# A change to a kernel

A Trainium2 kernel in raw Bass. Each change is traced through the code before it is run; then its result is given, and at the end why.

## The inputs

From the reference program:

~~~python
kernel_name = 'mk_perceiver_d1_seqx_r2_0c1513'
~~~

The reference program's inputs, by name, type and shape:

~~~text
x: float32 [16, 64, 512]
ctx_1024: float32 [16, 512, 512]
L0_xattn_Wq: float32 [512, 512]
L0_xattn_bq: float32 [512]
L0_xattn_Wk: float32 [512, 512]
L0_xattn_bk: float32 [512]
L0_xattn_Wv: float32 [512, 512]
L0_xattn_bv: float32 [512]
L0_xattn_Wo: float32 [512, 512]
L0_xattn_bo: float32 [512]
L0_attn_Wqkvg: float32 [2048, 512]
L0_attn_bqkvg: float32 [2048]
L0_attn_wave_frequency: float32 [16]
L0_attn_wave_damping: float32 [16]
L0_attn_wave_phase: float32 [16]
L0_attn_field_coupling: float32 [16, 16]
L0_attn_Wout: float32 [512, 512]
L0_attn_bout: float32 [512]
L0_ffn_W1: float32 [2048, 512]
L0_ffn_b1: float32 [2048]
L0_ffn_W2: float32 [512, 2048]
L0_ffn_b2: float32 [512]
~~~

## The kernel

This version passes the check below. Parts that the changes do not touch are left out, as marked.

~~~python
from contextlib import ExitStack
from concourse import bass, mybir
F32 = mybir.dt.float32
F32R = mybir.dt.float32r
I8 = mybir.dt.int8
ALU = mybir.AluOpType
ACT = mybir.ActivationFunctionType
AX = mybir.AxisListType
P = 128
B, T, D = 16, 64, 512
S = 512
SC = S // P
# ... lines 13 to 18 left out
NT = B * T // P
DC = D // P
FC = FF // P
# ... lines 22 to 33 left out
def perceiver_kernel(nc, x, ctx, wq, wk, wv, woT, bo, wgT, bg, freq, damp, phase, coup, woutT, bout, w1T, w2T, b2,
                     small, out):
    st = ExitStack()
    with st:
# ... lines 38 to 60 left out
        def f(ap):
            return ap.bitcast(F32)
# ... lines 63 to 73 left out
        mix_hi = sb("mix_hi", [P, P], F32R)
        mix_lo = sb("mix_lo", [P, P], F32R)
        ident = sb("ident", [P, P])
        ones = sb("ones", [P, 1])
# ... lines 78 to 86 left out
        b1c = sb("b1c", [P, FC])
        bqg = sb("bqg", [P, 2, DC])
# ... lines 89 to 97 left out
        wabs = sb("wabs", [P, 8])
        winv = sb("winv", [P, 4])
# ... lines 100 to 126 left out
        ((wvo_hi, wvo_lo, s_t, work, prob, at, amsb, amt_hi, amt_lo, wab_late),
# ... lines 128 to 130 left out
         (wab, turns, sum_k, sum_q, bias_x, sum_p)) = region(
# ... lines 132 to 141 left out
            [("wab", [P, 3, FF], F32), ("turns", [P, H, CT], F32), ("sum_k", [P, D], F32), ("sum_q", [P, D], F32),
             ("bias_x", [P, D], F32), ("sum_p", [P, D // 2], F32)])
        bank = [st.enter_context(nc.psum_tensor(f"bank{n}", [P, 512], F32)) for n in range(8)]
        small_in, bo_in, wo_in, wv_in = map(sem, ("small_in", "bo_in", "wo_in", "wv_in"))
        wst_in = [sem(f"wst_in{n}") for n in range(3)]
        wab_in = [sem(f"wab_in{n}") for n in range(3)]
# ... lines 148 to 154 left out
        consts, par_in, tpos_ok = sem("consts"), sem("par_in"), sem("tpos_ok")
# ... lines 156 to 159 left out
        sums_ok, sumq_ok, qbias_ps, qbias_ok, u_ps, ctok_sum, ctok_ok, xbias_ps, xbias_ok, xres_ok = map(sem, (
            "sums_ok", "sumq_ok", "qbias_ps", "qbias_ok", "u_ps", "ctok_sum", "ctok_ok", "xbias_ps", "xbias_ok",
            "xres_ok"))
        abs_ok, abssum_ps, scale_ok, scaled_ok, tern_ok, lag_turned, late_in = map(sem, (
            "abs_ok", "abssum_ps", "scale_ok", "scaled_ok", "tern_ok", "lag_turned", "late_in"))
# ... lines 165 to 171 left out
        prob_turned, at_ok, am_ps, am_ok, amt_ps, amt_hi_ok, amt_lo_ok, att_ps, x1_ok = map(sem, (
            "prob_turned", "at_ok", "am_ps", "am_ok", "amt_ps", "amt_hi_ok", "amt_lo_ok",
            "att_ps", "x1_ok"))
# ... lines 175 to 215 left out
        def w_chunk(k):
            q = k % 4
            return rows(w1T)[:, q, :] if k < 4 else rows(w2T)[:, 4 * q:4 * q + 4, :]
        def w_place(k, at):
            return at if k < 4 else at.rearrange("p (c n) -> p c n", c=4)
# ... lines 221 to 229 left out
            return 4 + t if t < 4 else t - 2
        def first_xn(t):
            return xn6[:, t, :] if t < NT - 2 else xn[:, t - NT + 2, :]
        lags = nc.dram_tensor("lags", (2, H, 2 * T), F32, kind="Internal").ap()
        def wvo_bank(d):
            return bank[(4, 5, 6, 4)[d]]
        def ctx_bank(j):
            return bank[(0, 1, 3, 5)[j]]
        def wst_tile(k):
            return wst2[:, k % 3, :] if k % 3 < 2 else wst[:, 3, :]
        block = st.enter_context(nc.Block())
        @block.sync
        def _(sp):
            def first_loads(o):
                sp.dma_start(wqraw[:, o, :], rows(wq)[:, o, :]).then_inc(wqk_in[o], 16)
                sp.dma_start(wkraw[:, o, :], rows(wk)[:, o, :]).then_inc(wqk_in[o], 16)
                if o == 0:
                    sp.dma_start(cols[:, :, :], small[0]).then_inc(small_in, 16)
                    for n, a in enumerate((freq, damp, phase)):
                        sp.dma_start(wpar[:, n, :], a.partition_broadcast(P)).then_inc(par_in, 16)
# ... lines 250 to 258 stand in the diff
                first_loads(o)
            for k in range(3):
                abs_load(k)
            sp.dma_start(woraw[:, :, :], rows(woT)).then_inc(wo_in, 16)
            sp.dma_start(bias_x[:, :], bo.partition_broadcast(P)).then_inc(bo_in, 16)
            def raw_load(i):
                both = ctx[2 * i:2 * i + 2].rearrange("b (m j) e -> j (b m) e", j=BLK)
                for g in (0, 2, 1, 3):
                    sp.dma_start(raw_pair(i)[BLK * g:BLK * g + BLK, :, :],
                                 both[:, :, 2 * BLK * g:2 * BLK * g + 2 * BLK]).then_inc(raw_in[i % 2], 16)
            def ctx_load(b):
                sp.dma_start(ctx_tile(b), rows(ctx[b])).then_inc(ctx_in[b % 6], 16)
            ctx_load(0)
# ... lines 272 to 279 stand in the diff
            sp.dma_start(b1c[:, :], small[1]).then_inc(small_in, 16)
            sp.dma_start(bqg[:, :, :], small[2]).then_inc(small_in, 16)
            for i in range(2, NT):
                sp.wait_ge(block_ok, DC * (i - 1))
                raw_load(i)
                if i == 2:
                    sp.wait_ge(ctok_ok, 1)
                    sp.wait_ge(mix_ok, 1)
                    sp.wait_ge(norm_ok, 1)
                else:
                    sp.wait_ge(am_ps, i - 2)
                ctx_load(2 * i)
                ctx_load(2 * i + 1)
                if i == 3:
                    sp.wait_ge(lag_ok, 2)
                    sp.wait_ge(tpos_ok, 5)
                    for m, part in enumerate((lag_hi, lag_lo)):
                        sp.dma_start(lags[m, :, T:2 * T], lag_none[0:H, :]).then_inc(lag_put, 16)
                        sp.dma_start(lags[m, :, 0:T], f(part[0:H, :])).then_inc(lag_put, 16)
            for n in range(4):
                if n == 0:
                    sp.wait_ge(block_ok, DC * (NT - 1))
                elif n == 1:
                    sp.wait_ge(am_ps, NT - 2)
                elif n == 3:
                    sp.wait_ge(block_ok, DC * NT)
                sp.dma_start(wg_tile(n), rows(wgT[n])).then_inc(wg_in[n], 16)
            sp.wait_ge(abs_ok, 2 * DC)
            sp.dma_start(bkb[:, :], bg[0].partition_broadcast(P)).then_inc(kvb_in, 16)
            sp.dma_start(bvb[:, :], bg[1].partition_broadcast(P)).then_inc(kvb_in, 16)
            sp.dma_start(bias_o[:, :], bout.partition_broadcast(P)).then_inc(bout_in, 16)
            for k in range(2 * DC):
                if k < 3:
                    sp.wait_ge(wg_lo_ok[k + 1], DC)
                else:
                    sp.wait_ge(tern_ok, k - 2)
                ternary_load(k)
            sp.wait_ge(v_ps, NT)
            sp.wait_ge(lag_put, 64)
            for m, part in enumerate((toe_hi, toe_lo)):
                shifted = bass.AP(tensor=lags.tensor, offset=m * H * 2 * T, ap=[[1, T], [2 * T, H], [1, T]])
                for q in range(2):
                    sp.dma_start(f(part[q * T:q * T + T, :, (1 - q) * T:(1 - q) * T + T]),
                                 shifted).then_inc(toe_in, 16)
            sp.wait_ge(tern_ok, 2 * DC)
            sp.dma_start(woutraw[:, :, :], rows(woutT)).then_inc(wout_in, 16)
            sp.wait_ge(conv_ps, H)
            sp.dma_start(bias_2[:, :], b2.partition_broadcast(P)).then_inc(b2_in, 16)
            for t in range(NT):
                sp.wait_ge(final_ok, t + 1)
                sp.dma_start(out_v[:, t, :], resid[:, t, :]).then_inc(stored, 16)
            sp.wait_ge(stored, 16 * NT)
        @block.gpsimd
        def _(pool):
            steps = [0]
            def link(ins):
# ... lines 336 to 348 stand in the diff
            pool.wait_ge(tpos_ok, 2)
            pool.iota(tpos[:, NC:CT], pattern=[[1, 1]], base=T - 1, channel_multiplier=-1,
                      allow_small_or_imprecise_dtypes=True).then_inc(tpos_ok, 1)
            def bc(row):
                return row.unsqueeze(2).to_broadcast([P, H, CT])
            pool.wait_ge(tpos_ok, 3)
            pool.tensor_scalar(tpos[:, :], tpos[:, :], 0.0, None, ALU.max).then_inc(tpos_ok, 1)
            pool.wait_ge(tpos_ok, 4)
            pool.wait_ge(par_in, 64)
            link(pool.tensor_tensor(targ[:, :, :], bc(wpar[:, 0, :]), tpos[:, :].unsqueeze(1).to_broadcast([P, H, CT]),
                                    ALU.mult))
            pool.tensor_tensor(targ[:, :, :], targ[:, :, :], bc(wpar[:, 2, :]), ALU.add).then_inc(tpos_ok, 1)
            def rstd(n):
                pool.wait_ge(ln_var, n + 1)
                pool.tensor_tensor(ln_rs[:, n:n + 1], ln_ve[:, n:n + 1], neg_half[:, :], ALU.pow).then_inc(ln_rstd, 1)
                pool.wait_ge(ln_rstd, 2 * n + 1)
                pool.tensor_scalar(ln_nb[:, n:n + 1], ln_mv[:, n, 0:1], ln_rs[:, n:n + 1], -1.0, ALU.mult,
                                   ALU.mult).then_inc(ln_rstd, 1)
            for t in range(NT):
                rstd(t)
            def attn_bias(t):
                pool.wait_ge(xbias_ok, 1)
# ... lines 371 to 414 left out
        def _(act):
# ... lines 416 to 430 left out
                act.activation(in_blocks(m1_hi[:, e, 0:D // 2]), blocks_first(bank[e][:, 0:D // 2]),
                               ACT.Copy).then_inc(m1_hi_ok, 1)
                act.activation(m1_hi[:, e, D // 2:D], bank[e][:, D // 2:D], ACT.Copy).then_inc(m1_hi_ok, 1)
            def wvo_hi_part(d):
                act.wait_ge(wvo_ps, d + 1)
                act.activation(wvo_hi[:, d, :], wvo_bank(d)[:, :], ACT.Copy).then_inc(wvo_hi_ok, 1)
            def first_tiles(ts):
                for t in ts:
                    ln_apply(t, t, first_xn(t))
            def first_xt(ts):
                for t in ts:
                    xt_part(t, t, turn_bank(t))
            def q_part(n):
                d, h = q_piece(n)
                act.wait_ge(q_ps, n + 1)
                act.activation(qT[:, d, half(h)], q_bank(n)[:, :], ACT.Identity, bias=qbias[:, d:d + 1],
                               scale=1.0).then_inc(q_ok, 1)
            first_tiles((0, 1, 2, 3, 4, 5))
            first_xt((0, 1, 2, 3))
            first_tiles((6, 7))
# ... lines 451 to 458 stand in the diff
            first_xt((6, 7))
            act.wait_ge(qbias_ok, 1)
            q_part(0)
            abs_part(1)
            q_part(1)
            abs_part(2)
            act.wait_ge(sumq_ok, DC)
            q_part(2)
            q_part(3)
# ... lines 468 to 474 stand in the diff
            q_part(6)
            q_part(7)
            def split_hi(n, hi, a, b):
                act.wait_ge(wg_in[n], 16)
                act.activation(hi[:, a:b, :], wg_tile(n)[:, a:b, :], ACT.Copy).then_inc(wg_hi_ok[n], b - a)
            def mt_part(i, j):
                act.wait_ge(ctx_turned, DC * i + j + 1)
                if i or j >= 2:
                    act.wait_ge(scored, DC * i + 2 * (j // 2) - 1)
                act.activation(mt[:, j % 2, :], ctx_bank(j)[:, :], ACT.Copy).then_inc(mt_ok, 1)
            def scores_part(p):
                act.wait_ge(scored, DC * (p + 1))
                if p:
                    act.wait_ge(exp_ok, p)
                    act.wait_ge(topk, 8 * p - 6)
                else:
                    act.wait_ge(ctok_ok, 1)
                act.activation(s_t[:, :], bank[2][:, :], ACT.Identity, bias=ctok[:, p:p + 1],
                               scale=1.0).then_inc(scores_ok, 1)
            def keep_exp(p):
# ... lines 495 to 497 left out
                act.activation(prob[:, :], s_t[:, :], ACT.Exp, bias=nmax[:, :], scale=SCALE).then_inc(exp_ok, 1)
            def at_part(p):
                act.wait_ge(prob_turned, p + 1)
                if p:
                    act.wait_ge(am_ps, p)
                act.activation(at[:, :, :, :], bank[4][:, :].rearrange("p (c b n) -> p b c n", c=SC, b=2),
                               ACT.Copy).then_inc(at_ok, 1)
            def am_part(p):
                act.wait_ge(am_ps, p + 1)
                if p:
                    act.wait_ge(amt_ps, p)
                act.activation(amsb[:, :], bank[5][:, :], ACT.Copy).then_inc(am_ok, 1)
            def amt_hi_part(p):
                act.wait_ge(amt_ps, p + 1)
                if p:
                    act.wait_ge(att_ps, p)
                act.activation(amt_hi[:, :], bank[7][:, :], ACT.Copy).then_inc(amt_hi_ok, 1)
            def ln2_apply(t):
                if t == 7:
                    act.wait_ge(xres_ok, NT)
                elif t:
# ... lines 519 to 534 stand in the diff
                if i >= 2:
                    am_part(i - 2)
                mt_part(i, 0)
                mt_part(i, 1)
                if i >= 2:
                    amt_hi_part(i - 2)
                if i >= 3:
# ... lines 542 to 551 stand in the diff
                if i == NT - 1:
                    split_hi(0, wk_hi, 0, DC)
                if i >= 1:
                    at_part(i - 1)
                if i >= 2:
                    ln2_apply(i - 2)
                scores_part(i)
# ... lines 559 to 568 stand in the diff
            amt_hi_part(6)
            split_hi(1, wv_hi, DC // 2, DC)
            at_part(7)
            act.wait_ge(scored, DC * NT)
            split_hi(2, wgq_hi, 0, DC)
            split_hi(3, wgg_hi, 0, DC)
            am_part(7)
            amt_hi_part(7)
            ln2_apply(6)
            xt_part(NT + 6, 6, ln2_bank(6))
            ln2_apply(7)
            def scale_part(k):
                act.wait_ge(scale_ok, 1)
                act.wait_ge(wst_in[k % 3], 16 * (k // 3 + 1))
                v = wst_tile(k)
                act.activation(v, v, ACT.Copy, scale=winv[:, 2 + k // 4:3 + k // 4]).then_inc(scaled_ok, 1)
            for t in range(NT):
                act.wait_ge(kb_ok, t + 1)
                if t >= 2:
                    act.wait_ge(dep_lo_ok, t - 1)
                if t < 2:
# ... lines 590 to 600 left out
            act.wait_ge(small_in, 48)
            for n in range(2 * DC):
# ... lines 603 to 606 left out
                act.activation(qfT[:, c, tokens], bank[4 + n % 4][:, :], ACT.Relu, bias=bqg[:, 0, c:c + 1],
# ... lines 608 to 612 left out
                act.activation(xn[:, n % 2, :], bank[4 + n % 4][:, :], ACT.Exp, bias=bqg[:, 0, c:c + 1],
# ... lines 614 to 624 left out
            for n in range(2 * DC + 1):
                if n < 2 * DC:
# ... lines 627 to 630 left out
                    act.activation(gate[:, n % 2, :], bank[6 + n % 2][:, :], ACT.Sigmoid, bias=bqg[:, 1, c:c + 1],
# ... lines 632 to 646 left out
                if n == 2 * DC - 1:
                    act.wait_ge(rinv_ok, NT)
                    act.activation(rsum[:, :], ones[:, :], ACT.Gelu)
# ... lines 650 to 655 left out
            for n in range(2 * FC):
# ... lines 657 to 661 left out
                act.activation(g32[:, n % 2, :], bank[n % 2][:, :], ACT.Gelu, bias=b1c[:, n % FC:n % FC + 1],
# ... lines 663 to 666 left out
        def _(dve):
            steps = [0]
            def link(ins):
                steps[0] += 1
                ins.then_inc(dve_step, 1)
                dve.wait_ge(dve_step, steps[0])
            def bc(row, n):
                return row.unsqueeze(2).to_broadcast([P, H, n])
# ... lines 675 to 712 left out
            dve.wait_ge(small_in, 16)
            link(dve.tensor_tensor(bqk[:, :], cols[:, 0, :], cols[:, 1, :], ALU.mult))
            link(dve.tensor_reduce(bqk1[:, :], bqk[:, :], AX.X, ALU.add))
            dve.wait_ge(par_in, 64)
            dve.tensor_reduce(nmax[0:H, :], cpl[0:H, :], AX.X, ALU.max, negate=True).then_inc(cmax_ok, 1)
# ... lines 718 to 725 left out
            dve.tensor_copy(qbias[:, :], bank[4][:, 0:DC + 1]).then_inc(qbias_ok, 1)
# ... lines 727 to 732 left out
            link(dve.tensor_scalar(z, u, 2.0, None, ALU.add))
            link(dve.reciprocal(z2, z))
            link(dve.tensor_tensor(z, u, z2, ALU.mult))
            link(dve.tensor_tensor(z2, z, z, ALU.mult))
            link(dve.memset(q, 0.0))
            for k in range(19, 1, -2):
                link(dve.scalar_tensor_tensor(out=q, in0=q, scalar=1.0 / k, in1=z2, op0=ALU.add, op1=ALU.mult))
            link(dve.scalar_tensor_tensor(out=q, in0=q, scalar=1.0, in1=z, op0=ALU.add, op1=ALU.mult))
            link(dve.tensor_scalar(a, wpar[:, 1, :], 0.0, None, ALU.max))
            link(dve.scalar_tensor_tensor(out=a, in0=q, scalar=2.0, in1=a, op0=ALU.mult, op1=ALU.add))
            dve.wait_ge(tpos_ok, 5)
            dve.tensor_tensor(tdec[:, :, :], bc(a, CT), tpos[:, :].unsqueeze(1).to_broadcast([P, H, CT]),
                              ALU.mult).then_inc(dec_ok, 1)
            link(dve.tensor_scalar(turns[:, :, :], targ[:, :, :], 1.0 / TWO_PI, ROUND, ALU.mult, ALU.add))
            link(dve.tensor_scalar(turns[:, :, :], turns[:, :, :], -ROUND, 1.0, ALU.add, ALU.mult))
            for part in (PI_HI, PI_MID, PI_LO):
                link(dve.scalar_tensor_tensor(out=targ[:, :, :], in0=turns[:, :, :], scalar=-part,
                                              in1=targ[:, :, :], op0=ALU.mult, op1=ALU.add))
            absolute(targ[:, :, :], targ[:, :, :]).then_inc(arg_ok, 1)
            dve.wait_ge(cexp_ok, 1)
            link(dve.reciprocal(rinv[0:H, 0:1], rsum[0:H, :]))
# ... lines 754 to 760 stand in the diff
                dve.wait_ge(u_ps, 1)
                if t != 6:
                    dve.wait_ge(ctok_sum, (t + 2) % NT)
                dve.scalar_tensor_tensor(out=sum_q[:, :], in0=bank[5][:, :], scalar=1.0, in1=first_xn(t),
                                         op0=ALU.mult, op1=ALU.mult, accum_out=ctok[:, t:t + 1]).then_inc(ctok_sum, 1)
            def xbias_sum():
                dve.wait_ge(wo_in, 16)
                dve.wait_ge(qbias_ok, 1)
                for o in range(DC):
                    row_sum(sum_k, woraw, 2, o).then_inc(sums_ok, 1)
                    dve.wait_ge(sums_ok, DC + o + 1)
            def xbias_part():
                dve.wait_ge(xbias_ps, 1)
                dve.wait_ge(bo_in, 16)
                dve.wait_ge(ctok_sum, 2)
                dve.tensor_tensor(xn[:, 1, :], bias_x[:, :], bank[7][:, :], ALU.add).then_inc(xbias_ok, 1)
            def mix_part():
                dve.wait_ge(coup_ps, 1)
                cview = bank[6][:, 0:H].unsqueeze(2).to_broadcast([P, H, E8])
                mview = mask8[:, :].unsqueeze(1).to_broadcast([P, H, E8])
                link(dve.tensor_tensor(cpr[:, :].rearrange("p (h e) -> p h e", e=E8), cview, mview, ALU.mult))
                link(dve.tensor_copy(mix_hi[:, :], cpr[:, :]))
                dve.tensor_tensor(mix_lo[:, :], cpr[:, :], f(mix_hi[:, :]), ALU.subtract).then_inc(mix_ok, 1)
# ... lines 784 to 798 left out
            def norm_part():
                dve.wait_ge(norm_ps, 1)
                dve.wait_ge(kern_ok, 3)
                link(dve.tensor_reduce(rnorm[:, :], bank[4][:, 0:P].rearrange("p (h c) -> p h c", h=H), AX.X, ALU.add))
                link(dve.tensor_scalar(rnorm[:, :], rnorm[:, :], 1e-8, None, ALU.max))
                link(dve.reciprocal(rnorm[:, :], rnorm[:, :]))
                dve.tensor_tensor(klag[:, :], klag[:, :], rnorm[:, :], ALU.mult).then_inc(norm_ok, 1)
            norm_part()
            token_part(4)
            token_part(5)
            dve.wait_ge(ctok_sum, NT)
            dve.tensor_scalar(ctok[:, :], ctok[:, :], qbias[:, DC:DC + 1], None, ALU.add).then_inc(ctok_ok, 1)
            dve.wait_ge(ctok_ok, 1)
            def wvo_lo_part(d):
                dve.wait_ge(wvo_hi_ok, d + 1)
                dve.tensor_tensor(wvo_lo[:, d, :], wvo_bank(d)[:, :], f(wvo_hi[:, d, :]),
                                  ALU.subtract).then_inc(wvo_lo_ok, 1)
            def lag_parts():
                dve.wait_ge(lag_turned, 1)
                spread = bank[5][0:H, T:2 * T]
                dve.tensor_copy(lag_hi[0:H, :], spread).then_inc(lag_ok, 1)
                dve.wait_ge(lag_ok, 1)
# ... lines 821 to 827 stand in the diff
            def ternary(k):
                dve.wait_ge(scaled_ok, k + 1)
                to = (w1t if k < 4 else w2t)[:, :, :].rearrange("p c n -> p (c n)")
                dve.tensor_scalar(to[:, k % 4 * FF:k % 4 * FF + FF], wst_tile(k), 1.0, -1.0, ALU.min,
                                  ALU.max).then_inc(tern_ok, 1)
            def split_lo(n, lo, hi, a=0, b=DC):
                for c in range(a, b):
                    dve.wait_ge(wg_hi_ok[n], c + 1)
                    dve.tensor_tensor(lo[:, c, :], wg_tile(n)[:, c, :], f(hi[:, c, :]),
                                      ALU.subtract).then_inc(wg_lo_ok[n], 1)
            def add_att(p):
                dve.wait_ge(xres_ok, p + 1)
                dve.wait_ge(att_ps, p + 1)
                dve.wait_ge(rinv_ok, p + 1)
                dve.scalar_tensor_tensor(out=resid[:, p, :], in0=bank[6][:, :], scalar=rinv[:, p:p + 1],
                                         in1=resid[:, p, :], op0=ALU.mult, op1=ALU.add).then_inc(x1_ok, 1)
            def ln2_stats(t):
                dve.wait_ge(x1_ok, t + 1)
                layer_stats(NT + t, t)
            def top8(p, k):
# ... lines 848 to 868 left out
                dve.wait_ge(amt_hi_ok, p + 1)
                dve.tensor_tensor(amt_lo[:, :], bank[7][:, :], f(amt_hi[:, :]), ALU.subtract).then_inc(amt_lo_ok, 1)
            def block_part(i, q):
                if q == 0:
                    dve.wait_ge(raw_in[i % 2], 64 * (i // 2 + 1))
                if i or q:
                    dve.wait_ge(scored, DC * i + 2 * q)
                else:
                    dve.wait_ge(q_ps, 2 * DC)
                for par in range(2):
                    dve.transpose(out=mt[:, 2 + par, :].rearrange("p (m i) -> p m i", i=BLK),
                                  in_=raw_pair(i)[:, 16 * par:16 * par + 16, BLK * q:BLK * q + BLK]).then_inc(block_ok, 1)
            for i in range(NT):
                block_part(i, 0)
                if i == 0:
                    block_part(0, 1)
                    wvo_lo_part(0)
                    continue
                top8(i - 1, 0)
                top8(i - 1, 1)
# ... lines 889 to 905 stand in the diff
                if i >= 2:
                    add_att(i - 2)
                    ln2_stats(i - 2)
                if i == NT - 1:
                    split_lo(0, wk_lo, wk_hi)
            top8(7, 0)
            top8(7, 1)
            top8(7, 2)
            top8(7, 3)
            kept_part(7)
            amt_lo_part(6)
            xt_lo_part(NT + 5, 5, ln2_bank(5))
            rinv_part(7)
            split_lo(1, wv_lo, wv_hi)
            dve.wait_ge(am_ps, NT)
            split_lo(2, wgq_lo, wgq_hi)
            add_att(6)
            amt_lo_part(7)
            ln2_stats(6)
            add_att(7)
            ln2_stats(7)
            dve.wait_ge(kvb_in, 32)
            dve.wait_ge(att_ps, NT)
            def deposit(t):
                dve.wait_ge(dep_hi_ok, t + 1)
                dve.tensor_tensor(dep_lo[:, t, :], xn[:, t % 2, :], f(dep_hi[:, t, :]),
                                  ALU.subtract).then_inc(dep_lo_ok, 1)
            for t in range(NT):
                feat = xn[:, t % 2, :]
                dve.wait_ge(k_ps, t + 1)
                dve.tensor_tensor(k_raw[:, t, :], bank[2 * (t % 2)][:, :], bkb[:, :], ALU.add).then_inc(kb_ok, 1)
                if t:
                    deposit(t - 1)
# ... lines 939 to 944 stand in the diff
                if t == 1:
                    xt_lo_part(NT + 7, 7, ln2_bank(7))
                dve.wait_ge(kact_ok, 2 * t + 2)
                dve.scalar_tensor_tensor(out=feat, in0=feat, scalar=1.0, in1=k_raw[:, t, :], op0=ALU.min,
                                         op1=ALU.add).then_inc(kfeat_ok, 1)
                dve.wait_ge(kfeat_ok, t + 1)
                dve.wait_ge(vb_ok, t + 1)
                dve.tensor_tensor(feat, feat, v_raw[:, t, :], ALU.mult).then_inc(dep_ok, 1)
            deposit(NT - 1)
            ternary(NT - 1)
            def q_feature(n):
                c, tokens = piece(n)
                dve.wait_ge(qact_ok, 2 * n + 2)
                dve.scalar_tensor_tensor(out=qfT[:, c, tokens], in0=xn[:, n % 2, :], scalar=1.0, in1=qfT[:, c, tokens],
                                         op0=ALU.min, op1=ALU.add).then_inc(qf_ok, 1)
            for n in range(2 * DC):
                q_feature(n)
            dve.wait_ge(tern_ok, 8)
            for h in range(1, H, 2):
                dve.wait_ge(conv_ps, h + 1)
# ... lines 965 to 1023 left out
                    dve.tensor_tensor(resid[:, t, :], bank[down_bank(t)][:, :], resid[:, t, :],
                                      ALU.add).then_inc(final_ok, 1)
        @block.tensor
        def _(pe):
            def three(to, w_hi, w_lo, x_hi, x_lo, first, last):
                pe.matmul(to, w_hi, x_lo, start=first, stop=False)
                pe.matmul(to, w_lo, x_hi, start=False, stop=False)
                return pe.matmul(to, w_hi, x_hi, start=False, stop=last)
            def turn(to, tile):
                for c in range(DC):
                    ins = pe.transpose(to[:, token(c)], tile[:, token(c)], ident[:, :])
                return ins
            def m1_step(o):
                pe.wait_ge(wqk_in[o], 32)
                for e in range(DC):
                    ins = pe.matmul(bank[e][:, :], wqraw[:, o, token(e)], wkraw[:, o, :], start=(o == 0),
                                    stop=(o == DC - 1))
                    if o == DC - 1:
                        ins.then_inc(m1_ps, 1)
            def turn_first(t):
                pe.wait_ge(ln_ready, t + 1)
# ... lines 1045 to 1053 stand in the diff
            pe.wait_ge(sump_ok, 1)
            pe.wait_ge(xt_lo_ok, 1)
            for e in range(DC):
                pe.matmul(bank[4][:, e:e + 1], (sum_p if e < 2 else sum_k)[:, token(e)], ones[:, :], start=True,
                          stop=True)
            pe.matmul(bank[4][:, DC:DC + 1], bqk1[:, :].to_broadcast([P, P]), ones[:, :], start=True,
                      stop=True).then_inc(qbias_ps, 1)
            def q_product(n):
                d, h = q_piece(n)
                if h:
                    pe.wait_ge(xt_lo_ok, NT)
                if n >= 4:
                    pe.wait_ge(q_ok, n - 3)
                for e in range(DC):
                    if n == 0:
                        pe.wait_ge(m1_lo_ok, 2 * e + 2)
                    ins = three(q_bank(n)[:, :], m1_hi[:, e, token(d)], m1_lo[:, e, token(d)], xt_hi[:, e, half(h)],
                                xt_lo[:, e, half(h)], e == 0, e == DC - 1)
                ins.then_inc(q_ps, 1)
            turn_first(4)
# ... lines 1074 to 1080 left out
            pe.wait_ge(sumq_ok, DC)
            pe.matmul(bank[5][:, :], ones[:, :].to_broadcast([P, P]), sum_q[:, :], start=True,
                      stop=True).then_inc(u_ps, 1)
            def coupling():
                pe.wait_ge(cpr_ok, 2)
                pe.wait_ge(xt_lo_ok, 7)
                pe.matmul(bank[6][:, 0:H], cpr[0:H, :], ident[0:H, 0:H], start=True, stop=True).then_inc(coup_ps, 1)
            def x_bias():
                pe.wait_ge(sums_ok, 2 * DC)
                pe.wait_ge(xt_lo_ok, NT)
                pe.matmul(bank[7][:, :], ones[:, :].to_broadcast([P, P]), sum_k[:, :], start=True,
                          stop=True).then_inc(xbias_ps, 1)
            def norms():
                pe.wait_ge(kern_ok, 3)
                pe.wait_ge(qbias_ok, 1)
                pe.matmul(bank[4][:, 0:P], ones[:, :].to_broadcast([P, P]), habs[:, :, :].rearrange("p h c -> p (h c)"),
                          start=True, stop=True).then_inc(norm_ps, 1)
            def lag_turn():
                pe.wait_ge(wvo_lo_ok, 2)
                pe.wait_ge(norm_ok, 1)
                pe.wait_ge(mt_ok, 2 * DC)
# ... lines 1102 to 1109 stand in the diff
                    if d == 0:
                        pe.wait_ge(wo_in, 16)
                        pe.wait_ge(wv_in, 16)
                        pe.wait_ge(norm_ok, 1)
                    elif d == 1:
                        pe.wait_ge(mt_ok, DC)
                    elif d == 2:
                        pe.wait_ge(mix_ok, 1)
                    else:
                        pe.wait_ge(wvo_lo_ok, 1)
                for v in vs:
                    ins = pe.matmul(wvo_bank(d)[:, :], wvraw[:, v, token(d)], woraw[:, v, :], start=(v == 0),
                                    stop=(v == DC - 1))
                if vs[-1] == DC - 1:
                    ins.then_inc(wvo_ps, 1)
            for n in range(3, 2 * DC):
                if n == 5:
                    coupling()
                if n == 6:
                    x_bias()
# ... lines 1130 to 1159 left out
            def chunk(i, j):
# ... lines 1161 to 1172 left out
                else:
                    pe.wait_ge(am_ok, i - 1)
# ... lines 1175 to 1177 left out
            def score(pair, s):
                if s % 2:
                    pe.wait_ge(block_ok, DC * pair + s + 1)
                else:
                    pe.wait_ge(mt_ok, DC * pair + s + 2)
                if s == 0:
                    if pair:
                        pe.wait_ge(scores_ok, pair)
# ... lines 1186 to 1188 left out
                for par in range(2):
                    b = 2 * pair + par
# ... lines 1191 to 1193 left out
            def weigh(pair):
                pe.wait_ge(at_ok, pair + 1)
                if pair == 0:
                    pe.wait_ge(lag_ok, 2)
                else:
                    pe.wait_ge(am_ok, pair)
                pe.wait_ge(mt_ok, DC * min(pair + 2, NT))
                for c in range(SC):
                    for par in range(2):
                        ins = pe.matmul(bank[5][par * T:par * T + T, :], at[:, par, c, :],
                                        ctx_tile(2 * pair + par)[:, c, :], start=(c == 0), stop=(c == SC - 1))
                ins.then_inc(am_ps, 1)
            def join(pair):
                pe.wait_ge(am_ok, pair + 1)
                if pair:
                    pe.wait_ge(amt_lo_ok, pair)
                else:
                    pe.wait_ge(xbias_ok, 1)
                turn(bank[7], amsb).then_inc(amt_ps, 1)
            def project(pair):
                pe.wait_ge(amt_lo_ok, pair + 1)
                if pair == 0:
# ... lines 1216 to 1223 stand in the diff
                ins.then_inc(att_ps, 1)
            def turn_prob(pair):
                pe.wait_ge(kept_ok, pair + 1)
                if pair:
                    pe.wait_ge(at_ok, pair)
                else:
                    pe.wait_ge(wvo_lo_ok, DC)
                if pair >= 2:
                    pe.wait_ge(xt_lo_ok, NT + min(pair - 1, 5))
                turn(bank[4], prob).then_inc(prob_turned, 1)
            def ln2_turn(t):
                pe.wait_ge(ln_ready, NT + t + 1)
                if t < 5:
                    pe.wait_ge(at_ok, t + 2)
                elif t == 5:
                    pe.wait_ge(mt_ok, DC * NT)
# ... lines 1240 to 1246 stand in the diff
                chunk(i, 0)
                chunk(i, 1)
                chunk(i, 2)
                if i >= 2:
                    join(i - 2)
# ... lines 1252 to 1259 stand in the diff
                    project(i - 2)
                if i == 0:
                    wvo_step(0, whole)
                if i == 1:
                    wvo_step(3, whole)
                    lag_turn()
                if i >= 1:
                    turn_prob(i - 1)
                score(i, 2)
                score(i, 3)
                if i >= 1:
                    weigh(i - 1)
                if i == 0:
                    wvo_step(1, whole)
                    wvo_step(2, whole)
            ln2_turn(5)
            k_product(0, (0, 1))
            join(6)
            k_product(0, (2, 3))
            k_product(1, whole)
            turn_prob(7)
            project(6)
            weigh(7)
            v_product(0, (0, 1))
# ... lines 1284 to 1294 stand in the diff
            def features(to, hi, lo, n):
                c, tokens = piece(n)
                for d in range(DC):
                    ins = three(to, hi[:, d, token(c)], lo[:, d, token(c)], xt_hi[:, d, tokens], xt_lo[:, d, tokens],
                                d == 0, d == DC - 1)
                return ins
            for n in range(2 * DC):
                if n >= 4:
                    pe.wait_ge(qact_ok, 2 * n - 6)
                features(bank[4 + n % 4][:, :], wgq_hi, wgq_lo, n).then_inc(wq_ps, 1)
            pe.wait_ge(dep_lo_ok, NT)
            pe.wait_ge(toe_zero, 4)
            pe.wait_ge(toe_in, 64)
            for h in range(H):
                if h >= 4:
                    pe.wait_ge(conv_odd_ok if h % 2 else conv_ok, h // 2 - 1)
                to = bank[h % 4][:, 0:NT * HD].rearrange("p (n c e) -> p n c e", n=NT, c=DC)
                three(to, toe_hi[:, h, :], toe_lo[:, h, :], dep_view(dep_hi, h), dep_view(dep_lo, h), True,
                      True).then_inc(conv_ps, 1)
            def wave_out(t):
# ... lines 1315 to 1334 left out
            for n in range(2 * DC + 1):
# ... lines 1336 to 1348 left out
                if n:
# ... lines 1350 to 1353 left out
                    three(bank[2 + m % 2][:, :], mix_hi[:, :], mix_lo[:, :], cvt_hi[:, m % 2, :], cvt_lo[:, m % 2, :],
# ... lines 1355 to 1395 left out
def kernel(x, ctx_1024, L0_xattn_Wq, L0_xattn_bq, L0_xattn_Wk, L0_xattn_bk, L0_xattn_Wv, L0_xattn_bv, L0_xattn_Wo,
# ... lines 1397 to 1425 left out
    for name, v in arrays.items():
        arrays[name] = v = np.ascontiguousarray(v)
        ins[name] = nc.dram_tensor(name, v.shape, mybir.dt.from_np(v.dtype), kind="ExternalInput").ap()
    out = nc.dram_tensor("out", (B, T, D), F32, kind="ExternalOutput").ap()
    small = [ins.pop(n) for n in ("attn_bias_cols", "b1_cols", "wave_bias_cols")]
    perceiver_kernel(nc, small=small, out=out, **ins)
    r = run_bass_kernel_spmd(nc, [arrays], core_ids=[0])
    return r.results[0]["out"]
~~~

## The check

Each version is built for the chip and then run in the instruction-level simulator with its race detector on. The run must end, and the outputs must be finite and agree with the reference within bounds. A version can fail by a data race, a semaphore race, a deadlock, NaN or inf, wrong values, a read of memory that it has not written, or a refusal by the build. The simulator fills memory that was never written with NaN and refuses most reads of bytes that still belong to an earlier tile. The race detector takes semaphore waits and drains, with what follows from them, as order. Queue order serves between TensorE's matmuls and transposes, except in the row-tile case below; on another engine it does not order a compute instruction's write after an earlier compute instruction's read, whatever the distance. It also counts as data races, when nothing orders them, two engines on one PSUM bank and 32-partition quadrant, reads included; two matmuls from different row tiles of one tiling mode into one bank and quadrant; and two Pool instructions in which different Q7 cores both read or both write the same 16 partitions, the cores being counted from each operand's start partition. A wait on an engine's compute instruction covers its earlier compute instructions. Most reads of SBUF or PSUM bytes last written under another tensor's name are refused, padding included.

## Change 1, to the kernel above

~~~diff
--- before.py
+++ after.py
@@ -250,9 +250,7 @@
                     sp.dma_start(cpl[0:H, :], coup).then_inc(par_in, 16)
                 sp.dma_start(resid[:, 2 * o:2 * o + 2, :], x_v[:, 2 * o:2 * o + 2, :]).then_inc(x_in[o], 16)
             def abs_load(k):
-                if k >= 3:
-                    sp.wait_ge(abs_ok, k - 2)
-                sp.dma_start(w_place(k, wab[:, k % 3, :]), w_chunk(k)).then_inc(wab_in[k % 3], 16)
+                sp.dma_start(w_place(k, wab[:, k, :]), w_chunk(k)).then_inc(wab_in[k], 16)
             def ternary_load(k):
                 sp.dma_start(w_place(k, wst_tile(k)), w_chunk(k)).then_inc(wst_in[k % 3], 16)
             for o in range(DC):
@@ -272,8 +270,6 @@
             ctx_load(1)
             raw_load(0)
             sp.dma_start(wvraw[:, :, :], rows(wv)).then_inc(wv_in, 16)
-            abs_load(3)
-            abs_load(4)
             raw_load(1)
             ctx_load(2)
             ctx_load(3)
@@ -336,13 +332,14 @@
                 steps[0] += 1
                 ins.then_inc(pool_step, 1)
                 pool.wait_ge(pool_step, steps[0])
+            pool.memset(f(mix_hi[:, :]), 0.0).then_inc(consts, 1)
             link(pool.memset(ident[:, :], 0.0))
             pool.affine_select(out=ident[:, :], in_=ident[:, :], compare_op=ALU.not_equal, fill=1.0, base=0,
                                pattern=[[-1, P]], channel_multiplier=1).then_inc(consts, 1)
             pool.memset(neg_half[:, :], -0.5).then_inc(consts, 1)
             pool.memset(half_pi[:, :], TWO_PI / 4).then_inc(consts, 1)
             pool.memset(ones[:, :], 1.0).then_inc(consts, 1)
-            pool.wait_ge(consts, 4)
+            pool.wait_ge(consts, 5)
             pool.memset(lag_none[:, :], 0.0).then_inc(tpos_ok, 1)
             pool.iota(tpos[:, 0:NC], pattern=[[P, NC]], base=0, channel_multiplier=1,
                       allow_small_or_imprecise_dtypes=True).then_inc(tpos_ok, 1)
@@ -451,8 +448,8 @@
             for e in range(DC):
                 m1_hi_part(e)
             def abs_part(k):
-                act.wait_ge(wab_in[k % 3], 16 * (k // 3 + 1))
-                v = wab[:, k % 3, :]
+                act.wait_ge(wab_in[k], 16)
+                v = wab[:, k, :]
                 act.activation(v, v, ACT.Abs, accum_out=wabs[:, k:k + 1]).then_inc(abs_ok, 1)
             first_xt((4, 5))
             abs_part(0)
@@ -468,7 +465,7 @@
             act.wait_ge(dec_ok, 1)
             act.activation(tdec[:, :, :], tdec[:, :, :], ACT.Exp, scale=-1.0).then_inc(cos_ok, 1)
             act.wait_ge(arg_ok, 1)
-            act.wait_ge(consts, 4)
+            act.wait_ge(consts, 5)
             act.activation(targ[:, :, :], targ[:, :, :], ACT.Sin, bias=half_pi[:, :], scale=-1.0).then_inc(cos_ok, 1)
             q_part(4)
             q_part(5)
@@ -519,16 +516,11 @@
                     act.wait_ge(xn_turned, NT + t)
                 ln_apply(NT + t, t, ln2_xn(t))
             def late_load(k):
-                if k == 5:
-                    act.wait_ge(xbias_ok, 1)
-                    act.wait_ge(qbias_ok, 1)
-                else:
-                    act.wait_ge(abs_ok, k)
+                act.wait_ge(abs_ok, k)
                 act.dma_start(w_place(k, wab_late[:, :]), w_chunk(k)).then_inc(late_in, 16)
             def late_abs(k):
-                act.wait_ge(late_in, 16 * (k - 4))
+                act.wait_ge(late_in, 16 * (k - 2))
                 act.activation(wab_late[:, :], wab_late[:, :], ACT.Abs, accum_out=wabs[:, k:k + 1]).then_inc(abs_ok, 1)
-            late_load(5)
             for i in range(NT):
                 if i == 1:
                     wvo_hi_part(2)
@@ -542,10 +534,10 @@
                     xt_part(NT + i - 3, i - 3, ln2_bank(i - 3))
                 mt_part(i, 2)
                 mt_part(i, 3)
+                if 2 <= i <= 6:
+                    late_abs(i + 1)
                 if i == 0:
-                    abs_part(3)
-                    abs_part(4)
-                    act.wait_ge(abs_ok, 5)
+                    act.wait_ge(abs_ok, 3)
                     wvo_hi_part(0)
                 if i == 1:
                     wvo_hi_part(3)
@@ -559,10 +551,8 @@
                 keep_exp(i)
                 if i == 0:
                     wvo_hi_part(1)
-                if i < 3:
-                    late_abs(5 + i)
-                if i < 2:
-                    late_load(6 + i)
+                if 1 <= i <= 5:
+                    late_load(i + 2)
             am_part(6)
             xt_part(NT + 5, 5, ln2_bank(5))
             split_hi(1, wv_hi, 0, DC // 2)
@@ -754,7 +744,7 @@
             link(dve.tensor_scalar(cpl[0:H, :], cpl[0:H, :], rinv[0:H, 0:1], None, ALU.mult))
             dve.tensor_copy(cpr[0:H, :].rearrange("p (h e) -> p h e", e=E8),
                             cpl[0:H, :].unsqueeze(2).to_broadcast([H, H, E8])).then_inc(cpr_ok, 1)
-            dve.wait_ge(consts, 4)
+            dve.wait_ge(consts, 5)
             dve.tensor_reduce(mask8[:, :], ident[:, :].rearrange("p (h e) -> p e h", e=E8), AX.X,
                               ALU.add).then_inc(cpr_ok, 1)
             def token_part(t):
@@ -821,7 +811,7 @@
                 dve.tensor_tensor(lag_lo[0:H, :], spread, f(lag_hi[0:H, :]), ALU.subtract).then_inc(lag_ok, 1)
             def scales():
                 dve.wait_ge(abssum_ps, 1)
-                link(dve.tensor_reduce(winv[:, 0:2], bank[6][:, 0:2 * DC].rearrange("p (n k) -> p n k", n=2), AX.X,
+                link(dve.tensor_reduce(winv[:, 0:2], bank[5][:, 0:2 * DC].rearrange("p (n k) -> p n k", n=2), AX.X,
                                        ALU.add))
                 link(dve.tensor_scalar(winv[:, 0:2], winv[:, 0:2], 1.0 / (FF * D), 1e-8, ALU.mult, ALU.max))
                 dve.reciprocal(winv[:, 2:4], winv[:, 0:2]).then_inc(scale_ok, 1)
@@ -889,17 +879,15 @@
                 if i == 1:
                     wvo_lo_part(1)
                     wvo_lo_part(2)
-                if i == 3:
-                    scales()
                 top8(i - 1, 2)
                 if i >= 2:
                     amt_lo_part(i - 2)
                 top8(i - 1, 3)
                 kept_part(i - 1)
                 rinv_part(i - 1)
-                block_part(i, 1)
                 if i >= 3:
                     xt_lo_part(NT + i - 3, i - 3, ln2_bank(i - 3))
+                block_part(i, 1)
                 if i == 1:
                     wvo_lo_part(3)
                     lag_parts()
@@ -939,6 +927,7 @@
                     ternary(t - 1)
                 else:
                     xt_lo_part(NT + 6, 6, ln2_bank(6))
+                    scales()
                     split_lo(3, wgg_lo, wgg_hi)
                 dve.wait_ge(v_ps, t + 1)
                 dve.tensor_tensor(v_raw[:, t, :], bank[2 * (t % 2) + 1][:, :], bvb[:, :], ALU.add).then_inc(vb_ok, 1)
@@ -1045,9 +1034,12 @@
                 if t >= 4:
                     pe.wait_ge(xt_lo_ok, t - 1)
                 turn(turn_bank(t), first_xn(t)).then_inc(xn_turned, 1)
+            pe.wait_ge(consts, 1)
+            for n in range(8):
+                pe.matmul(bank[7][:, 0:P], f(mix_hi[:, :]), f(mix_hi[:, :]), start=True, stop=True)
             for o in range(DC - 1):
                 m1_step(o)
-            pe.wait_ge(consts, 4)
+            pe.wait_ge(consts, 5)
             for t in range(4):
                 turn_first(t)
             m1_step(DC - 1)
@@ -1102,8 +1094,8 @@
                 pe.transpose(bank[5][0:H, T:2 * T], klag[0:T, :], ident[0:T, 0:T]).then_inc(lag_turned, 1)
             def totals():
                 pe.wait_ge(abs_ok, 2 * DC)
-                pe.wait_ge(x1_ok, 1)
-                pe.matmul(bank[6][:, 0:2 * DC], ones[:, :].to_broadcast([P, P]), wabs[:, :], start=True,
+                pe.wait_ge(am_ok, NT)
+                pe.matmul(bank[5][:, 0:2 * DC], ones[:, :].to_broadcast([P, P]), wabs[:, :], start=True,
                           stop=True).then_inc(abssum_ps, 1)
             def wvo_step(d, vs):
                 if vs[0] == 0:
@@ -1216,8 +1208,6 @@
                     pe.wait_ge(wvo_lo_ok, DC)
                 else:
                     pe.wait_ge(x1_ok, pair)
-                if pair == 1:
-                    pe.wait_ge(scale_ok, 1)
                 for d in range(DC):
                     ins = three(bank[6][:, :], amt_hi[:, token(d)], amt_lo[:, token(d)], wvo_hi[:, d, :],
                                 wvo_lo[:, d, :], d == 0, d == DC - 1)
@@ -1240,7 +1230,7 @@
                 elif t == 6:
                     pe.wait_ge(at_ok, NT)
                 else:
-                    pe.wait_ge(am_ok, NT)
+                    pe.wait_ge(scale_ok, 1)
                 turn(ln2_bank(t), ln2_xn(t)).then_inc(xn_turned, 1)
             whole = tuple(range(DC))
             for i in range(NT):
@@ -1252,8 +1242,6 @@
                 chunk(i, 3)
                 if i >= 3:
                     ln2_turn(i - 3)
-                if i == 3:
-                    totals()
                 score(i, 0)
                 score(i, 1)
                 if i >= 2:
@@ -1284,11 +1272,13 @@
             join(7)
             v_product(0, (2, 3))
             project(7)
+            totals()
             v_product(1, whole)
             ln2_turn(6)
-            ln2_turn(7)
             for t in range(2, NT):
                 k_product(t, whole)
+                if t == 2:
+                    ln2_turn(7)
                 v_product(t, whole)
             pe.wait_ge(wg_lo_ok[2], DC)
             pe.wait_ge(xt_lo_ok, 2 * NT)
~~~

### Trace

1. The diff, hunk by hunk.
   - SP `abs_load`: the `abs_ok` wait goes, and `wab[:, k, :]` and `wab_in[k]` serve k = 0..2.
   - SP: `abs_load(3)` and `abs_load(4)` go from between the `wvraw` load and `raw_load(1)`.
   - Pool: a zero memset of `mix_hi` increments `consts`; the Pool wait becomes 5.
   - ACT `abs_part`: indices follow `wab`. The `consts` wait before `Sin` becomes 5.
   - ACT `late_load`/`late_abs`: chunks 3..7 through `wab_late`, loads at i = 1..5, abs at i = 2..6. The `xbias_ok` and `qbias_ok` waits go, and `abs_ok` 5 becomes 3.
   - DVE: `consts` 5; `scales` reads bank 5 and moves to t = 0 of the key loop; `xt_lo_part` moves before `block_part(i, 1)`.
   - PE: eight warm-up matmuls into bank 7; `consts` 5; `totals` into bank 5 after `project(7)`; `ln2_turn(7)` waits `scale_ok` and moves after `k_product(2)`; one `scale_ok` wait goes from `project`.

2. `consts`. Can `pe.wait_ge(consts, 1)` be met by another increment than the memset's? The next instruction is `link(pool.memset(ident...))`, whose `pool_step` wait covers the earlier memset before `affine_select` issues. The first count is therefore the memset's. The total is 1 + 1 + 3 = 5, and the four printed waits say 5. Closed.

3. Warm-up operands. `f(mix_hi[:, :])` is written by Pool in full before the PE reads it, under the same name. DVE later writes `mix_hi` in `mix_part` after `coup_ps`, and that PE increment covers the warm-up reads. Bank 7 is next written by the PE itself. The Trainium skill's PSUM page says matmuls complete in program order, so the junk zeros land before later results. Closed.

4. The late chunks. At i = 1, `late_load(3)` waits `abs_ok` 3, given by `abs_part(0..2)`. At i = 2, `late_abs(3)` waits `late_in` 16 and raises `abs_ok` to 4, then `late_load(4)` waits 4. At i = 5, `late_abs(6)` gives 7 and `late_load(7)` waits 7. At i = 6, `late_abs(7)` waits 16*5 = 80, which five loads supply. Each load waits for the previous abs, so only one is in flight.

5. `wab_late` shares a region with `sum_k`, `sum_q`, `bias_x`, `sum_p`. Does losing `xbias_ok` leave it open? `scores_part(0)` on ACT waits `ctok_ok` 1 before i = 1. That DVE increment covers earlier DVE work. The call of `xbias_part` is in left-out lines; the printed body after `norm_part()` has none before the main loop, which points to a call before `ctok_ok`. `qbias_ok` is waited before `q_part(0)`. Nothing is shown open here.

6. `totals` in bank 5. `pe.wait_ge(am_ok, NT)` covers ACT's last read of bank 5 by `am_part(7)`. DVE reads after `abssum_ps`. `ln2_turn(7)` formerly guarded by `am_ok` now waits `scale_ok`, which follows the DVE read. Can it deadlock? DVE reaches `scales` at t = 0 after `xt_lo_part(NT + 6, ...)`, which needs `ln2_turn(6)`; the PE issues that, and `totals`, before `k_product(2)`. There is no cycle in the printed lines; the inner waits of `k_product` are left out.

7. DVE order. `xt_lo_part(NT + i - 3)` needs `ln2_turn(i - 3)`, issued after `chunk(i, 3)` and before `score(i, 0)`. Of the scores, only `score(i, 2)` and `score(i, 3)` come to need `block_part(i, 1)`. At i = 3 the printed waits form no cycle.

8. The removed SP waits. `abs_load(3)` and `abs_load(4)` carried `sp.wait_ge(abs_ok, 1)` and `sp.wait_ge(abs_ok, 2)`. These gated `raw_load(1)`, `ctx_load(2)`, `ctx_load(3)` and then
   `sp.dma_start(b1c[:, :], small[1]).then_inc(small_in, 16)` and
   `sp.dma_start(bqg[:, :, :], small[2]).then_inc(small_in, 16)`.
   What now stands before these? SP's stream is `first_loads`, three `abs_load`s, `wo`, `bo`, `ctx_load(0)`, `ctx_load(1)`, `raw_load(0)`, `wv`, `raw_load(1)` and two more context loads. No wait appears among them; the first is `sp.wait_ge(block_ok, DC * (i - 1))`, after both.

9. Does anything wait on a partial count of `small_in`? DVE has `dve.wait_ge(small_in, 16)` before it reads `cols[:, 0, :]`. `cols` is the first DMA on that semaphore, and `b1c` and `bqg` are the second and third.
   - Before: the wait at 16 led to `bqk1`, then `qbias_ps`, then `qbias_ok`, then ACT's `q_part(0)` and `abs_part(1)`, then `abs_ok` 2, then SP's wait. The `b1c` load was issued only after DVE had passed 16, so only `cols` could supply that count.
   - After: `cols`, `b1c` and `bqg` can all be in flight, worth 48 in all. The value 16 can come from `b1c` or from a mix of partial increments. The Trainium skill's DMA page says DMAs on one queue do not complete in order, and that two in flight on one semaphore can satisfy a wait before the first has landed.

   Can another wait restore the order? `par_in`, `wab_in`, `x_in` and the rest are not waited by SP. Nothing orders the `b1c` increment after DVE's wait.

10. Remaining places. The destinations of `raw_load(1)` and `ctx_load(2)`, `ctx_load(3)` also lost their gate; whether they share bytes with earlier tiles is left out. ACT's `small_in` 48 wait is the full total and is sound.

11. Weighing. The bank 5 move, the chunk counts and the warm-up close on printed lines. The `small_in` threshold of 16 does not: removing two `abs_load`s took away the only order between DVE's wait and two later increments of the same semaphore. The detector works from order, so this should be reported on any schedule, whatever the actual timing. A data race through an overlay in step 10 is only possible. The forecast is a semaphore race on `small_in`.

Verdict before the run: it fails with a semaphore race (chance of passing: 6 in 100).

### Result

The version failed with a semaphore race.

~~~text
SemaphoreRace: SP (I-87) increments semaphore 100:small_in from 16 to 32 and is not ordered after DVE (I-1243)'s wait for it >= 16, which can be met by SP (I-54) (incremented it to 16) and also by this update: on hardware the wait may pass after either.
~~~

## Trying a fix

Step 9 found this fault: SP I-87 takes small_in from 16 to 32, likely the b1c load, unordered after DVE I-1243's wait for 16, meant for I-54. SP must follow that wait before both later loads; waiting on qbias_ok there leaves the context loads ungated.

~~~diff
--- before.py
+++ after.py
@@ -274,4 +274,5 @@
             ctx_load(2)
             ctx_load(3)
+            sp.wait_ge(qbias_ok, 1)
             sp.dma_start(b1c[:, :], small[1]).then_inc(small_in, 16)
             sp.dma_start(bqg[:, :, :], small[2]).then_inc(small_in, 16)
~~~

DVE raises qbias_ok after its wait for small_in 16, so both later increments now follow that wait, and the total stays 48. The old gate, abs_ok 2, already followed qbias_ok, so no new cycle is visible. The remaining risk is a hidden second fault: an overlay under raw_load(1) or the ungated context loads, a wab_late overlap, or a cycle through the moved ln2_turn(7). Chance of passing: 77 in 100.

The patched version passed the check.

The patched version passes, so the run bears out the cause; it was not run on a chip. The wait cures the fault: DVE raises `qbias_ok` after its wait for 16. It gives up only the early issue of `b1c` and `bqg`; `raw_load(1)` and `ctx_load(2)`, `ctx_load(3)` stay ungated. A semaphore of their own for `b1c` and `bqg` would also do. The naming of I-87 as the `b1c` load, marked likely, fits the printed order: `b1c` is the second of the three DMAs on `small_in`, and the message has I-87 take the count from 16 to 32.

## Why change 1 failed

A `>=` wait for a count is safe from a later increment when that increment is ordered after the wait, or after the increments the wait counted. The message applies the rule, and the Trainium skill's DMA page agrees: DMAs in flight on one semaphore can fill a count before the first has landed. Before the change, `abs_load(4)` held SP at `abs_ok` 2. A chip could read `cols` stale; not run there.

The trace in hindsight. The forecast was right, by the right cause. Steps 8 and 9 decided it, and both hold; step 11 rests on them.

Step 5 is a guess in part: the call of `xbias_part` is in left-out lines, and "points to a call before `ctok_ok`" is inference. Step 6 leaves the inner waits of `k_product` open, and step 10 the destinations of `raw_load(1)` and the context loads. The patched version keeps all of these and passes, so the simulator reports no fault in them.

Step 7 has one slip: by the printed waits `score(i, 2)` itself waits for `mt_ok`, and of the two only `score(i, 3)` waits for the `block_ok` count that `block_part(i, 1)` raises. Its conclusion does not depend on that.

To carry over. When a change removes a wait from a DMA queue, check each later DMA on that queue that shares a semaphore with an earlier one: a partial-count wait on that semaphore needs something else to hold the later increment back.
